# A change to a kernel

A Trainium2 kernel in Tile for eight cores. Each change is traced through the code before it is run; then its result is given, and at the end why.

## The inputs

From the reference program:

~~~python
kernel_name = 'mk_adaln_d1_jaxref_r4_e501ff'
_drawn_inputs = setup_float32
def setup_float32(seed: int=0):
    np.random.seed(seed)
    _w = jnp.asarray
    def _L0_attn_setup():
        import jax, jax.numpy as jnp
        import numpy as np
        N_HEAD = 16
        key = jax.random.key(0)
        k1, k2, k3 = jax.random.split(key, 3)
        B, T, C = (4, 512, 512)
        x = jax.random.normal(k1, (B, T, C), dtype=jnp.float32)
        W_attn = jax.random.normal(k2, (3 * C, C), dtype=jnp.float32) * 0.02
        W_proj = jax.random.normal(k3, (C, C), dtype=jnp.float32) * 0.02
        return {'x': x, 'W_attn': W_attn, 'W_proj': W_proj}
    _L0_attn_in = _L0_attn_setup()
    def _L0_ffn_setup():
        import jax, jax.numpy as jnp
        import numpy as np
        B, P = (32, 64)
        DIMS = [512, 1024, 1024, 512]
        key = jax.random.key(0)
        ks = jax.random.split(key, 7)
        def lin(k, fan_out, fan_in):
            s = 1.0 / np.sqrt(fan_in)
            return jax.random.uniform(k, (fan_out, fan_in), jnp.float32, -s, s)
        return {'classifier_input': jax.random.normal(ks[0], (B, P, DIMS[0]), jnp.float32), 'W1': lin(ks[1], DIMS[1], DIMS[0]), 'b1': jax.random.uniform(ks[2], (DIMS[1],), jnp.float32, -0.02, 0.02), 'W2': lin(ks[3], DIMS[2], DIMS[1]), 'b2': jax.random.uniform(ks[4], (DIMS[2],), jnp.float32, -0.02, 0.02), 'W3': lin(ks[5], DIMS[3], DIMS[2]), 'b3': jax.random.uniform(ks[6], (DIMS[3],), jnp.float32, -0.02, 0.02)}
    _L0_ffn_in = _L0_ffn_setup()
    _L0_c = _w((lambda *s: np.random.randn(*s).astype(np.float32) * 0.05)(8, 512))
    _L0_wmod = _w((lambda *s: np.random.randn(*s).astype(np.float32) * 0.05)(512, 6 * 512) * 512 ** (-0.5))
    _d = {'L0_attn_x': _L0_attn_in['x'], 'L0_attn_W_attn': _L0_attn_in['W_attn'], 'L0_attn_W_proj': _L0_attn_in['W_proj'], 'L0_ffn_W1': _L0_ffn_in['W1'], 'L0_ffn_b1': _L0_ffn_in['b1'], 'L0_ffn_W2': _L0_ffn_in['W2'], 'L0_ffn_b2': _L0_ffn_in['b2'], 'L0_ffn_W3': _L0_ffn_in['W3'], 'L0_ffn_b3': _L0_ffn_in['b3'], 'L0_c': _L0_c, 'L0_wmod': _L0_wmod}
    _x0 = _d['L0_attn_x']
    _d['L0_attn_x'] = jax.random.normal(jax.random.fold_in(jax.random.key(0), 1), (8, 512, 512), dtype=_x0.dtype)
    del _x0
    return _d
def setup_float32(seed=0):
    import zlib
    import numpy as np
    out = dict(_drawn_inputs(seed))
    spreads = {}
    factors = {'L0_attn_W_attn': 8.0,
     'L0_attn_W_proj': 8.0,
     'L0_ffn_W1': 10.56,
     'L0_ffn_b1': 64.0,
     'L0_ffn_b2': 64.0,
     'L0_ffn_b3': 63.723,
     'L0_ffn_W2': 2.973}
    for name, (base, spread) in spreads.items():
        noise = np.random.default_rng([zlib.crc32(name.encode()), seed]).standard_normal(out[name].shape)
        drawn = base * np.exp(spread * noise) if base else spread * noise
        out[name] = jnp.asarray(drawn.astype(out[name].dtype))
    for name, factor in factors.items():
        out[name] = (out[name] * factor).astype(out[name].dtype)
    return out
def setup_inputs():
    return {k: jnp.asarray(v).astype(jnp.bfloat16) for k, v in setup_float32(0).items()}
~~~

## The kernel

This version passes the check below.

~~~python
import concourse.bass as bass
import concourse.tile as tile
from concourse import mybir
from concourse.libnrt import PhysicalAddress, TRN2_NUM_CORES_PER_NODE
from concourse.replica_groups import (
    get_dma_mask_from_physical,
    logical_to_physical_core_id,
)
F32 = mybir.dt.float32
BF16 = mybir.dt.bfloat16
ALU = mybir.AluOpType
ACT = mybir.ActivationFunctionType
AX = mybir.AxisListType
ENG = mybir.EngineType
P = 128
BATCH = ("core_a", "core_b", "hbm")
NG = {0: 4, 1: 2, 2: 1, 3: 1}
SCALE = float(32.0 ** -0.5)
GAP = object()
def input_shard_spec():
    return {
        "L0_attn_x": (BATCH, None, None),
        "L0_c": (BATCH, None),
    }
def rank0_route(arm):
    node, rank = arm.pa.node_id, arm.logical % 8
    mine = arm.logical % TRN2_NUM_CORES_PER_NODE
    phys0 = logical_to_physical_core_id(mine - rank, node)
    me = logical_to_physical_core_id(mine, node)
    target = PhysicalAddress.from_phys(phys0, node_id=node)
    mask = get_dma_mask_from_physical(me, phys0)
    return rank, target.pnc, target.rid, mask
def kernel(tc, ins, outs):
    nc = tc.nc
    x = ins["L0_attn_x"][0]
    c = ins["L0_c"]
    wat, wpr = ins["L0_attn_W_attn"], ins["L0_attn_W_proj"]
    w1, w2, w3 = ins["L0_ffn_W1"], ins["L0_ffn_W2"], ins["L0_ffn_W3"]
    b1, b2, b3 = ins["L0_ffn_b1"], ins["L0_ffn_b2"], ins["L0_ffn_b3"]
    wmod = ins["L0_wmod"]
    out = outs[0]
    V, S, G, T = nc.vector, nc.scalar, nc.gpsimd, nc.tensor
    from contextlib import ExitStack
    with ExitStack() as ctx:
        cp = ctx.enter_context(tc.sbuf_pool(name="const", bufs=1))
        wk = ctx.enter_context(tc.sbuf_pool(name="work", bufs=2))
        ps = ctx.enter_context(tc.psum_pool(name="ps", bufs=5))
        pg = ctx.enter_context(tc.psum_pool(name="pg", bufs=3))
        S.preload_act_table_set("natural_log_exp_and_others")
        x_sb = cp.tile([P, 4, 512], BF16, name="x_sb")
        c_sb = cp.tile([P, 4], BF16, name="c_sb")
        S.dma_start(out=c_sb[:], in_=c[0, :].rearrange("(k p) -> p k", p=P))
        for i in range(4):
            nc.sync.dma_start(out=x_sb[:, i, :], in_=x[i * P:(i + 1) * P, :])
        wm = cp.tile([P, 4, 3072], BF16, name="wm")
        wmr = wmod.rearrange("(k p) j -> p k j", p=P)
        for j in (0, 512):
            nc.sync.dma_start(out=wm[:, :, j:j + 512], in_=wmr[:, :, j:j + 512])
        waT = cp.tile([P, 4, 1536], BF16, name="waT")
        wpT = cp.tile([P, 4, 512], BF16, name="wpT")
        w1T = cp.tile([P, 4, 1024], BF16, name="w1T")
        w2T = cp.tile([P, 8, 1024], BF16, name="w2T")
        w3T = cp.tile([P, 8, 512], BF16, name="w3T")
        for f0, f1 in ((0, 256), (512, 768), (1024, 1536), (256, 512), (768, 1024)):
            nc.sync.dma_start_transpose(out=waT[:, :, f0:f1], in_=wat[f0:f1, :])
        b_sb = cp.tile([20, P], BF16, name="b_sb")
        nc.sync.dma_start(out=b_sb[0:8, :], in_=b1.rearrange("(k p) -> k p", p=P))
        nc.sync.dma_start(out=b_sb[8:16, :], in_=b2.rearrange("(k p) -> k p", p=P))
        nc.sync.dma_start(out=b_sb[16:20, :], in_=b3.rearrange("(k p) -> k p", p=P))
        nc.sync.dma_start(out=wm[:, :, 1024:3072], in_=wmr[:, :, 1024:3072])
        nc.sync.dma_start_transpose(out=wpT[:], in_=wpr[:, :])
        for f in range(2):
            nc.sync.dma_start_transpose(
                out=w1T[:, :, f * 512:(f + 1) * 512], in_=w1[f * 512:(f + 1) * 512, :])
        for f in range(4):
            nc.sync.dma_start_transpose(
                out=w2T[:, :, f * 256:(f + 1) * 256], in_=w2[f * 256:(f + 1) * 256, :])
        for f in range(2):
            nc.sync.dma_start_transpose(
                out=w3T[:, :, f * 256:(f + 1) * 256], in_=w3[f * 256:(f + 1) * 256, :])
        ident = cp.tile([P, P], BF16, name="ident")
        G.memset(ident[:], 0.0)
        G.affine_select(out=ident[:], in_=ident[:], compare_op=ALU.not_equal, fill=1.0,
                        base=0, pattern=[[-1, P]], channel_multiplier=1)
        zero = cp.tile([P, 512], BF16, name="zero")
        V.memset(zero[:], 0.0)
        warm = ps.tile([P, 512], F32, name="warm", tag="s")
        for k in range(20):
            T.matmul(warm[:], lhsT=zero[:, 0:P], rhs=zero[:], start=True, stop=True)
        eps = cp.tile([P, 1], F32, name="eps")
        V.memset(eps[:], 1e-5)
        one = cp.tile([P, 1], F32, name="one")
        V.memset(one[:], 1.0)
        mhalf = cp.tile([P, 4], F32, name="mhalf")
        G.memset(mhalf[:], -0.5)
        ones = cp.tile([P, P], BF16, name="ones")
        V.memset(ones[:], 1.0)
        M = []
        for i in range(4):
            m = cp.tile([P, P], BF16, name=f"M{i}")
            V.memset(m[:], 0.0)
            M.append(m)
        ca = wk.tile([P, 4], F32, name="ca")
        S.activation(ca[:], c_sb[:], ACT.Abs)
        S.activation(ca[:], ca[:], ACT.Exp, scale=-1.0)
        S.activation(ca[:], ca[:], ACT.Ln, bias=one[:])
        th = wk.tile([P, 4], F32, name="th")
        V.scalar_tensor_tensor(out=th[:], in0=c_sb[:], scalar=0.0, in1=ca[:], op0=ALU.min, op1=ALU.subtract)
        S.activation(th[:], th[:], ACT.Exp)
        V.tensor_tensor(out=th[:], in0=th[:], in1=c_sb[:], op=ALU.mult)
        sc = cp.tile([P, 3, 4], BF16, name="sc")
        for q in range(3):
            V.tensor_copy(out=sc[:, q, :], in_=th[:])
            if q < 2:
                V.tensor_tensor(out=th[:], in0=th[:], in1=sc[:, q, :], op=ALU.subtract)
        md = cp.tile([P, 24], F32, name="md")
        def mod_cols(j0, j1):
            mp = pg.tile([P, j1 - j0, 3], F32, name="mp", tag="g")
            for j in range(j0, j1):
                for k in range(4):
                    T.matmul(mp[:, j - j0, :], lhsT=wm[:, k, j * P:(j + 1) * P],
                             rhs=sc[:, :, k], start=(k == 0), stop=(k == 3))
            V.tensor_reduce(out=md[:, j0:j1], in_=mp[:], axis=AX.X, op=ALU.add)
        def layernorm(src, dst, w):
            n = len(src)
            st = wk.tile([P, n, 6], F32, name="st" + w)
            mv = wk.tile([P, n, 2], F32, name="mv" + w)
            for k in range(n):
                V.bn_stats(out=st[:, k, :], in_=src[k])
                V.bn_aggr(out=mv[:, k, :], in_=st[:, k, :])
            rs = wk.tile([P, n], F32, name="rs" + w)
            S.activation(rs[:], mv[:, :, 1], ACT.Ln, bias=eps[:])
            S.activation(rs[:], rs[:], ACT.Exp, scale=-0.5)
            for k in range(n):
                V.tensor_scalar(out=dst[k], in0=src[k], scalar1=mv[:, k, 0:1], scalar2=rs[:, k:k + 1],
                                op0=ALU.subtract, op1=ALU.mult)
        xn = cp.tile([P, 4, 512], BF16, name="xn")
        for i in (0, 2):
            layernorm([x_sb[:, i, :], x_sb[:, i + 1, :]], [xn[:, i, :], xn[:, i + 1, :]], "1")
        mod_cols(0, 8)
        V.tensor_scalar(out=md[:, 4:8], in0=md[:, 4:8], scalar1=1.0, scalar2=None, op0=ALU.add)
        h1T = cp.tile([P, 4, 512], BF16, name="h1T")
        for ct in range(4):
            tp = ps.tile([P, 512], BF16, name="tp", tag="s")
            for i in range(4):
                T.transpose(tp[:, i * P:(i + 1) * P], xn[:, i, ct * P:(ct + 1) * P], ident[:])
            if ct % 2:
                S.activation(h1T[:, ct, :], tp[:], ACT.Identity, bias=md[:, ct:ct + 1], scale=md[:, 4 + ct:5 + ct])
            else:
                V.tensor_scalar(out=h1T[:, ct, :], in0=tp[:], scalar1=md[:, 4 + ct:5 + ct],
                                scalar2=md[:, ct:ct + 1], op0=ALU.mult, op1=ALU.add)
        maskn = cp.tile([P, P], BF16, name="maskn")
        G.memset(maskn[:], 0.0)
        G.affine_select(out=maskn[:], in_=maskn[:], compare_op=ALU.is_ge, fill=-1e30,
                        base=0, pattern=[[-1, P]], channel_multiplier=1)
        maskT = cp.tile([P, P], BF16, name="maskT")
        G.memset(maskT[:], 0.0)
        G.affine_select(out=maskT[:], in_=maskT[:], compare_op=ALU.is_ge, fill=-1e30,
                        base=0, pattern=[[1, P]], channel_multiplier=-1)
        sel4 = cp.tile([P, 4], BF16, name="sel4")
        G.memset(sel4[:], 0.0)
        for r in range(4):
            G.affine_select(out=sel4[:], in_=sel4[:], compare_op=ALU.not_equal, fill=-1.0,
                            base=-32 * r, pattern=[[-1, 4]], channel_multiplier=1)
        sel = cp.tile([P, 4, P], BF16, name="sel")
        G.tensor_copy(out=sel[:], in_=sel4[:, :, None].to_broadcast([P, 4, P]))
        QT = cp.tile([P, 4, 512], BF16, name="QT")
        KT = cp.tile([P, 4, 512], BF16, name="KT")
        vsb = cp.tile([P, 4, 512], BF16, name="vsb")
        def qk(g):
            for ft, dst in ((g, QT), (4 + g, KT)):
                qp = pg.tile([P, 512], F32, name="qp", tag="g")
                for ct in range(4):
                    T.matmul(qp[:], lhsT=waT[:, ct, ft * P:(ft + 1) * P], rhs=h1T[:, ct, :],
                             start=(ct == 0), stop=(ct == 3))
                    if ct < 3:
                        yield 0.27
                evac(dst[:, g, :], qp[:])
                yield 0.27
        def vproj(i):
            vp = pg.tile([P, 512], F32, name="vp", tag="g")
            for ct in range(4):
                T.matmul(vp[:], lhsT=h1T[:, ct, i * P:(i + 1) * P], rhs=waT[:, ct, 1024:1536],
                         start=(ct == 0), stop=(ct == 3))
                if ct < 3:
                    yield 0.27
            evac(vsb[:, i, :], vp[:])
            yield 0.27
        flip = [0]
        def evac(dst, src):
            flip[0] ^= 1
            if flip[0]:
                S.activation(dst, src, ACT.Copy)
            else:
                V.tensor_copy(out=dst, in_=src)
        gb_sb = cp.tile([P, 3, 512], BF16, name="gb_sb")
        wpS = cp.tile([P, 4, 512], BF16, name="wpS")
        w3S = cp.tile([P, 8, 512], BF16, name="w3S")
        w1S = cp.tile([P, 4, 1024], BF16, name="w1S")
        bT = cp.tile([P, 20], F32, name="bT")
        b1T = cp.tile([P, 8], F32, name="b1T")
        def fold_gates():
            bp = pg.tile([P, 20], BF16, name="bp", tag="g")
            T.transpose(bp[:], b_sb[:], ident[0:20, 0:20])
            V.tensor_copy(out=bT[:], in_=bp[:])
            yield 0.1
            for half in (0, 1):
                mp = pg.tile([P, 8, 3], F32, name="mp", tag="g")
                j0 = 8 + 8 * half
                for j in range(j0, j0 + 8):
                    for k in range(4):
                        T.matmul(mp[:, j - j0, :], lhsT=wm[:, k, j * P:(j + 1) * P],
                                 rhs=sc[:, :, k], start=(k == 0), stop=(k == 3))
                    if j % 4 == 3:
                        yield 0.5
                V.tensor_reduce(out=md[:, j0:j0 + 8], in_=mp[:], axis=AX.X, op=ALU.add)
            yield GAP
            V.tensor_scalar(out=md[:, 16:20], in0=md[:, 16:20], scalar1=1.0, scalar2=None, op0=ALU.add)
            gate = cp.tile([P, 12], F32, name="gate")
            md2 = md[:, 8:24].rearrange("p (a b) -> p a b", b=4)[:, 0:4:3, :]
            ab = wk.tile([P, 2, 4], F32, name="ab")
            sg = wk.tile([P, 2, 4], F32, name="sg")
            V.tensor_scalar(out=ab[:], in0=md2, scalar1=-1.0, scalar2=0.25, op0=ALU.mult, op1=ALU.max)
            V.tensor_scalar(out=sg[:], in0=md2, scalar1=0.0, scalar2=2.0, op0=ALU.is_ge, op1=ALU.mult)
            V.tensor_tensor(out=ab[:], in0=ab[:], in1=md2, op=ALU.max)
            V.scalar_tensor_tensor(out=gate[:, 0:8].rearrange("p (a b) -> p a b", b=4), in0=sg[:], scalar=-1.0,
                                   in1=ab[:], op0=ALU.add, op1=ALU.mult)
            V.tensor_tensor(out=gate[:, 8:12], in0=gate[:, 4:8], in1=bT[:, 16:20], op=ALU.mult)
            yield GAP
            dgs = []
            for q in range(3):
                for ct in range(4):
                    dg = wk.tile([P, P], BF16, name="dg", bufs=12)
                    V.tensor_scalar(out=dg[:], in0=ident[:], scalar1=gate[:, q * 4 + ct:q * 4 + ct + 1], scalar2=None, op0=ALU.mult)
                    dgs.append(dg)
                yield GAP
            for q in range(3):
                gp = pg.tile([P, 512], F32, name="gp", tag="g")
                for ct in range(4):
                    T.matmul(gp[:, ct * P:(ct + 1) * P], lhsT=ones[:], rhs=dgs[q * 4 + ct][:], start=True, stop=True)
                S.activation(gb_sb[:, q, :], gp[:], ACT.Copy)
                yield 0.27
                yield GAP
            for ct in range(4):
                V.tensor_tensor(out=wpS[:, ct, :], in0=wpT[:, ct, :], in1=gb_sb[:, 0, :], op=ALU.mult)
        def fold_w1():
            sbr = wk.tile([P, 4], BF16, name="sbr")
            V.tensor_copy(out=sbr[:], in_=md[:, 12:16])
            for k in range(2):
                yield GAP
            b1p = pg.tile([P, 8], F32, name="b1p", tag="g")
            for ft in range(8):
                for ct in range(4):
                    T.matmul(b1p[:, ft:ft + 1], lhsT=w1T[:, ct, ft * P:(ft + 1) * P], rhs=sbr[:, ct:ct + 1],
                             start=(ct == 0), stop=(ct == 3))
                if ft % 4 == 3:
                    yield 0.5
            V.tensor_tensor(out=b1T[:], in0=b1p[:], in1=bT[:, 0:8], op=ALU.add)
            for ct in range(4):
                yield GAP
                V.tensor_scalar(out=w1S[:, ct, :], in0=w1T[:, ct, :], scalar1=md[:, 16 + ct:17 + ct], scalar2=None, op0=ALU.mult)
            for hh in range(2):
                G.tensor_tensor(out=w3S[:, hh * 4:hh * 4 + 4, :], in0=w3T[:, hh * 4:hh * 4 + 4, :],
                                in1=gb_sb[:, 1:2, :].to_broadcast([P, 4, 512]), op=ALU.mult)
        aT = [cp.tile([P, 4, P], BF16, name=f"aT{i}") for i in range(4)]
        def att_scores(i, g0, rs):
            ng = NG[i]
            tiles = {r: ps.tile([P, ng, (i + 1) * P], F32, name="sq", tag="s") for r in rs}
            for r in rs:
                T.matmul(tiles[r][:, :, i * P:(i + 1) * P], lhsT=ident[:], rhs=maskn[:, None, :].to_broadcast([P, ng, P]),
                         start=True, stop=False, skip_group_check=True)
            for gi in range(ng):
                for r in rs:
                    pr = slice(32 * r, 32 * r + 32)
                    T.matmul(tiles[r][:, gi, :], lhsT=QT[pr, g0 + gi, i * P:(i + 1) * P],
                             rhs=KT[pr, g0 + gi, 0:(i + 1) * P], start=False, stop=(gi == ng - 1), skip_group_check=True)
            for r in rs:
                V.tensor_reduce(out=M[i][:, 32 * r + g0:32 * r + g0 + ng], in_=tiles[r][:], axis=AX.X, op=ALU.max)
        def att_max(i):
            mp = ps.tile([P, P], BF16, name="mtp", tag="s")
            T.transpose(mp[:], M[i][:], ident[:])
            mT = wk.tile([P, P], BF16, name="mT", bufs=3)
            V.tensor_copy(out=mT[:], in_=mp[:])
            return mT
        def att_probs(i, g0, mT):
            ng, n = NG[i], i + 1
            tiles = [ps.tile([P, ng, n, P], F32, name="sk", tag="s") for r in range(4)]
            for r in range(4):
                T.matmul(tiles[r][:, :, i, :], lhsT=ident[:], rhs=maskT[:, None, :].to_broadcast([P, ng, P]),
                         start=True, stop=False, skip_group_check=True)
            for gi in range(ng):
                for j in range(n):
                    for r in range(4):
                        pr = slice(32 * r, 32 * r + 32)
                        T.matmul(tiles[r][:, gi, j, :], lhsT=KT[pr, g0 + gi, j * P:(j + 1) * P],
                                 rhs=QT[pr, g0 + gi, i * P:(i + 1) * P],
                                 start=False, stop=False, skip_group_check=True)
            for gi in range(ng):
                for r in range(4):
                    pr = slice(32 * r, 32 * r + 32)
                    T.matmul(tiles[r][:, gi, :, :], lhsT=sel[pr, g0 + gi, :],
                             rhs=mT[pr, None, :].to_broadcast([32, n, P]),
                             start=False, stop=(gi == ng - 1), skip_group_check=True)
            PT = wk.tile([P, 4, ng, n, P], BF16, name="PT")
            for r in range(4):
                S.activation(PT[:, r], tiles[r][:], ACT.Exp, scale=SCALE)
            return PT
        def att_out(i, g0, PT):
            ng, n = NG[i], i + 1
            nsub = min(ng, 2)
            for s0 in range(0, ng, nsub):
                av = pg.tile([P, 2, nsub, P], F32, name="av", tag="g")
                for kind in (1, 0):
                    for gi in range(nsub):
                        for j in range(n):
                            for r in range(4):
                                h = (g0 + s0 + gi) * 4 + r
                                lhsT = ones[:, 0:32] if kind else vsb[:, j, h * 32:(h + 1) * 32]
                                T.matmul(av[32 * r:32 * r + 32, kind, gi, :], lhsT=lhsT,
                                         rhs=PT[:, r, s0 + gi, j, :], start=(j == 0), stop=(j == n - 1))
                rec = wk.tile([P, nsub, P], F32, name="rec")
                S.activation(rec[:], av[:, 1], ACT.Ln)
                S.activation(rec[:], rec[:], ACT.Exp, scale=-1.0)
                V.tensor_tensor(out=aT[i][:, g0 + s0:g0 + s0 + nsub, :], in0=av[:, 0], in1=rec[:], op=ALU.mult)
        res = cp.tile([P, 4, 512], BF16, name="res")
        land = cp.tile([P, 7, 4, 512], BF16, name="land")
        def tail(i):
            yp = pg.tile([P, 512], F32, name="yp", tag="g")
            for ct in range(4):
                T.matmul(yp[:], lhsT=aT[i][:, ct, :], rhs=wpS[:, ct, :], start=(ct == 0), stop=(ct == 3))
            x1 = wk.tile([P, 512], BF16, name="x1")
            V.tensor_tensor(out=x1[:], in0=yp[:], in1=x_sb[:, i, :], op=ALU.add)
            st = wk.tile([P, 6], F32, name="st2")
            V.bn_stats(out=st[:], in_=x1[:])
            mv = wk.tile([P, 2], F32, name="mv2")
            V.bn_aggr(out=mv[:], in_=st[:])
            ve = wk.tile([P, 1], F32, name="ve2")
            V.tensor_scalar(out=ve[:], in0=mv[:, 1:2], scalar1=1e-5, scalar2=None, op0=ALU.add)
            rs = wk.tile([P, 1], F32, name="rs2")
            G.tensor_tensor(out=rs[:], in0=ve[:], in1=mhalf[:, 0:1], op=ALU.pow)
            xb = cp.tile([P, 512], F32, name=f"x1b{i}")
            G.tensor_tensor(out=xb[:], in0=x1[:], in1=gb_sb[:, 2, :], op=ALU.add)
            yield 1.05
            yield GAP
            yield GAP
            xn2 = wk.tile([P, 512], BF16, name="xn2")
            V.tensor_scalar(out=xn2[:], in0=x1[:], scalar1=mv[:, 0:1], scalar2=rs[:], op0=ALU.subtract, op1=ALU.mult)
            tp2 = pg.tile([P, 4, P], BF16, name="tp2", tag="g")
            for ct in range(4):
                T.transpose(tp2[:, ct, :], xn2[:, ct * P:(ct + 1) * P], ident[:])
            h2 = wk.tile([P, 4, P], BF16, name="h2")
            S.activation(h2[:], tp2[:], ACT.Copy)
            yield 0.27
            yield GAP
            g1 = wk.tile([P, 8, P], BF16, name="g1")
            g2 = wk.tile([P, 8, P], BF16, name="g2")
            for w, nk, src, dst, bt, b0 in ((w1S, 4, h2, g1, b1T, 0), (w2T, 8, g1, g2, bT, 8)):
                for f0 in (0, 4):
                    fp = pg.tile([P, 4, P], F32, name="fp", tag="g")
                    for f in range(4):
                        for ct in range(nk):
                            T.matmul(fp[:, f, :], lhsT=w[:, ct, (f0 + f) * P:(f0 + f + 1) * P], rhs=src[:, ct, :],
                                     start=(ct == 0), stop=(ct == nk - 1))
                        if f < 3:
                            yield 0.07 * nk
                    for f in range(4):
                        d, sr = dst[:, f0 + f, :], fp[:, f, :]
                        bias = bt[:, b0 + f0 + f:b0 + f0 + f + 1]
                        if f0:
                            V.tensor_scalar(out=d, in0=sr, scalar1=bias, scalar2=0.0, op0=ALU.add, op1=ALU.max)
                        else:
                            S.activation(d, sr, ACT.Relu, bias=bias)
                    yield 0.07 * nk
                yield GAP
            op = pg.tile([P, 512], F32, name="op", tag="g")
            for ct in range(8):
                T.matmul(op[:], lhsT=g2[:, ct, :], rhs=w3S[:, ct, :], start=(ct == 0), stop=(ct == 7))
                if ct < 7:
                    yield 0.27
            V.tensor_tensor(out=res[:, i, :], in0=op[:], in1=xb[:], op=ALU.add)
            yield 0.27
        queue = []
        def fill(budget):
            while queue and budget > 0:
                c = next(queue[0], None)
                if c is None:
                    queue.pop(0)
                elif c is GAP:
                    return
                else:
                    budget -= c
        def run(gen):
            for _ in gen:
                pass
        steps = [(i, g0) for i in (3, 2, 1, 0) for g0 in range(0, 4, NG[i])]
        need = {g: qk(g) for g in (2, 3)}
        more = {0: [need[2], need[3], fold_gates(), fold_w1()]}
        with tc.manual_schedule(engines={ENG.PE, ENG.Activation, ENG.DVE}):
            run(qk(0))
            att_scores(*steps[0], (0, 1))
            att_scores(*steps[0], (2, 3))
            run(qk(1))
            for i in range(4):
                run(vproj(i))
            for n, st in enumerate(steps):
                nxt = steps[n + 1] if n + 1 < len(steps) else None
                queue.extend(more.get(n, []))
                mT = att_max(st[0])
                fill(0.3)
                PT = att_probs(*st, mT)
                fill(0.6)
                if nxt:
                    if nxt[0] == 3 and nxt[1] in need:
                        run(need[nxt[1]])
                    att_scores(*nxt, (0, 1))
                    fill(0.7)
                    att_scores(*nxt, (2, 3))
                fill(0.5)
                att_out(*st, PT)
                if st[1] + NG[st[0]] == 4:
                    queue.append(tail(st[0]))
                fill(0.5)
            live = list(queue)
            while live:
                for gen in list(live):
                    while True:
                        c = next(gen, None)
                        if c is None:
                            live.remove(gen)
                        if c is None or c is GAP:
                            break
        with tc.collective(replica_groups=[list(range(8))], shared_outs=[land[:]], sems=4) as cc:
            for arm in tc.SwitchCoreId([ENG.Pool, ENG.SP]):
                rank, pnc, rid, mask = rank0_route(arm)
                if rank:
                    for i in range(4):
                        cc.remote_dma(land[:, rank - 1, i, :], res[:, i, :], remote_sem=cc.sems[i],
                                      pid=pnc, routing_id=rid, dma_engine_mask=mask)
                else:
                    cc.wait_entry_barrier(synchronizes=[land[:]])
                    total = 0
                    for r in range(1, 8):
                        src = logical_to_physical_core_id((arm.logical % TRN2_NUM_CORES_PER_NODE) + r, arm.pa.node_id)
                        me = logical_to_physical_core_id(arm.logical % TRN2_NUM_CORES_PER_NODE, arm.pa.node_id)
                        total += get_dma_mask_from_physical(src, me).bit_count()
                    for i in range(4):
                        nc.sync.dma_start(out=out[0, i * P:(i + 1) * P, :], in_=res[:, i, :])
                    for i in range(4):
                        cc.wait_inc(cc.sems[i], total, acquire=[land[:, :, i, :]])
                        nc.sync.dma_start(
                            out=out[1:8, i * P:(i + 1) * P, :].rearrange("b p o -> p b o"), in_=land[:, :, i, :])
~~~

## The check

Each version is built for the chip and then run in the instruction-level simulator with its race detector on. The run must end, and the outputs must be finite and agree with the reference within bounds. A version can fail by a data race, a semaphore race, a deadlock, NaN or inf, wrong values, a read of memory that it has not written, or a refusal by the build. The simulator fills memory that was never written with NaN and refuses most reads of bytes that still belong to an earlier tile. Tile gives a tile its slot at its first write; tiles of one tag take their slots in the order in which the code first writes them, while other ready work may be reordered; a deadlock over slots is found when the kernel is built.

## Change 1, to the kernel above

~~~diff
--- before.py
+++ after.py
@@ -17,6 +17,7 @@
 NG = {0: 4, 1: 2, 2: 1, 3: 1}
 SCALE = float(32.0 ** -0.5)
 GAP = object()
+WARM = True
 def input_shard_spec():
     return {
         "L0_attn_x": (BATCH, None, None),
@@ -187,6 +188,7 @@
             evac(vsb[:, i, :], vp[:])
             yield 0.27
         flip = [0]
+        traced = set()
         def evac(dst, src):
             flip[0] ^= 1
             if flip[0]:
@@ -194,9 +196,6 @@
             else:
                 V.tensor_copy(out=dst, in_=src)
         gb_sb = cp.tile([P, 3, 512], BF16, name="gb_sb")
-        wpS = cp.tile([P, 4, 512], BF16, name="wpS")
-        w3S = cp.tile([P, 8, 512], BF16, name="w3S")
-        w1S = cp.tile([P, 4, 1024], BF16, name="w1S")
         bT = cp.tile([P, 20], F32, name="bT")
         b1T = cp.tile([P, 8], F32, name="b1T")
         def fold_gates():
@@ -242,8 +241,11 @@
                 yield 0.27
                 yield GAP
             for ct in range(4):
-                V.tensor_tensor(out=wpS[:, ct, :], in0=wpT[:, ct, :], in1=gb_sb[:, 0, :], op=ALU.mult)
+                V.tensor_tensor(out=wpT[:, ct, :], in0=wpT[:, ct, :], in1=gb_sb[:, 0, :], op=ALU.mult)
+            traced.add("gates")
         def fold_w1():
+            while "gates" not in traced:
+                yield GAP
             sbr = wk.tile([P, 4], BF16, name="sbr")
             V.tensor_copy(out=sbr[:], in_=md[:, 12:16])
             for k in range(2):
@@ -258,10 +260,11 @@
             V.tensor_tensor(out=b1T[:], in0=b1p[:], in1=bT[:, 0:8], op=ALU.add)
             for ct in range(4):
                 yield GAP
-                V.tensor_scalar(out=w1S[:, ct, :], in0=w1T[:, ct, :], scalar1=md[:, 16 + ct:17 + ct], scalar2=None, op0=ALU.mult)
+                V.tensor_scalar(out=w1T[:, ct, :], in0=w1T[:, ct, :], scalar1=md[:, 16 + ct:17 + ct], scalar2=None, op0=ALU.mult)
             for hh in range(2):
-                G.tensor_tensor(out=w3S[:, hh * 4:hh * 4 + 4, :], in0=w3T[:, hh * 4:hh * 4 + 4, :],
+                G.tensor_tensor(out=w3T[:, hh * 4:hh * 4 + 4, :], in0=w3T[:, hh * 4:hh * 4 + 4, :],
                                 in1=gb_sb[:, 1:2, :].to_broadcast([P, 4, 512]), op=ALU.mult)
+            traced.add("w1")
         aT = [cp.tile([P, 4, P], BF16, name=f"aT{i}") for i in range(4)]
         def att_scores(i, g0, rs):
             ng = NG[i]
@@ -269,25 +272,34 @@
             for r in rs:
                 T.matmul(tiles[r][:, :, i * P:(i + 1) * P], lhsT=ident[:], rhs=maskn[:, None, :].to_broadcast([P, ng, P]),
                          start=True, stop=False, skip_group_check=True)
-            for gi in range(ng):
+            def products():
+                for gi in range(ng):
+                    for r in rs:
+                        pr = slice(32 * r, 32 * r + 32)
+                        T.matmul(tiles[r][:, gi, :], lhsT=QT[pr, g0 + gi, i * P:(i + 1) * P],
+                                 rhs=KT[pr, g0 + gi, 0:(i + 1) * P], start=False, stop=(gi == ng - 1), skip_group_check=True)
+            def maxima():
                 for r in rs:
-                    pr = slice(32 * r, 32 * r + 32)
-                    T.matmul(tiles[r][:, gi, :], lhsT=QT[pr, g0 + gi, i * P:(i + 1) * P],
-                             rhs=KT[pr, g0 + gi, 0:(i + 1) * P], start=False, stop=(gi == ng - 1), skip_group_check=True)
-            for r in rs:
-                V.tensor_reduce(out=M[i][:, 32 * r + g0:32 * r + g0 + ng], in_=tiles[r][:], axis=AX.X, op=ALU.max)
+                    V.tensor_reduce(out=M[i][:, 32 * r + g0:32 * r + g0 + ng], in_=tiles[r][:], axis=AX.X, op=ALU.max)
+            return products, maxima
+        def scores_now(i, g0, rs):
+            for stage in att_scores(i, g0, rs):
+                stage()
         def att_max(i):
-            mp = ps.tile([P, P], BF16, name="mtp", tag="s")
+            mp = pg.tile([P, P], BF16, name="mtp", tag="g")
             T.transpose(mp[:], M[i][:], ident[:])
             mT = wk.tile([P, P], BF16, name="mT", bufs=3)
             V.tensor_copy(out=mT[:], in_=mp[:])
             return mT
-        def att_probs(i, g0, mT):
+        def att_probs(i, g0, mT, ahead=None):
             ng, n = NG[i], i + 1
             tiles = [ps.tile([P, ng, n, P], F32, name="sk", tag="s") for r in range(4)]
             for r in range(4):
                 T.matmul(tiles[r][:, :, i, :], lhsT=ident[:], rhs=maskT[:, None, :].to_broadcast([P, ng, P]),
                          start=True, stop=False, skip_group_check=True)
+            early = att_scores(*ahead) if ahead else ()
+            if early:
+                early[0]()
             for gi in range(ng):
                 for j in range(n):
                     for r in range(4):
@@ -304,10 +316,13 @@
             PT = wk.tile([P, 4, ng, n, P], BF16, name="PT")
             for r in range(4):
                 S.activation(PT[:, r], tiles[r][:], ACT.Exp, scale=SCALE)
+            if early:
+                early[1]()
             return PT
         def att_out(i, g0, PT):
             ng, n = NG[i], i + 1
             nsub = min(ng, 2)
+            last = []
             for s0 in range(0, ng, nsub):
                 av = pg.tile([P, 2, nsub, P], F32, name="av", tag="g")
                 for kind in (1, 0):
@@ -321,40 +336,49 @@
                 rec = wk.tile([P, nsub, P], F32, name="rec")
                 S.activation(rec[:], av[:, 1], ACT.Ln)
                 S.activation(rec[:], rec[:], ACT.Exp, scale=-1.0)
-                V.tensor_tensor(out=aT[i][:, g0 + s0:g0 + s0 + nsub, :], in0=av[:, 0], in1=rec[:], op=ALU.mult)
+                def mult(dst=aT[i][:, g0 + s0:g0 + s0 + nsub, :], av=av, rec=rec):
+                    V.tensor_tensor(out=dst, in0=av[:, 0], in1=rec[:], op=ALU.mult)
+                last.append(mult)
+                if len(last) > 1:
+                    last.pop(0)()
+            return last
         res = cp.tile([P, 4, 512], BF16, name="res")
         land = cp.tile([P, 7, 4, 512], BF16, name="land")
         def tail(i):
+            while "gates" not in traced:
+                yield GAP
             yp = pg.tile([P, 512], F32, name="yp", tag="g")
             for ct in range(4):
-                T.matmul(yp[:], lhsT=aT[i][:, ct, :], rhs=wpS[:, ct, :], start=(ct == 0), stop=(ct == 3))
-            x1 = wk.tile([P, 512], BF16, name="x1")
+                T.matmul(yp[:], lhsT=aT[i][:, ct, :], rhs=wpT[:, ct, :], start=(ct == 0), stop=(ct == 3))
+            x1 = wk.tile([P, 512], BF16, name="x1", bufs=3)
             V.tensor_tensor(out=x1[:], in0=yp[:], in1=x_sb[:, i, :], op=ALU.add)
-            st = wk.tile([P, 6], F32, name="st2")
+            st = wk.tile([P, 6], F32, name="st2", bufs=4)
             V.bn_stats(out=st[:], in_=x1[:])
-            mv = wk.tile([P, 2], F32, name="mv2")
+            mv = wk.tile([P, 2], F32, name="mv2", bufs=4)
             V.bn_aggr(out=mv[:], in_=st[:])
-            ve = wk.tile([P, 1], F32, name="ve2")
+            ve = wk.tile([P, 1], F32, name="ve2", bufs=4)
             V.tensor_scalar(out=ve[:], in0=mv[:, 1:2], scalar1=1e-5, scalar2=None, op0=ALU.add)
-            rs = wk.tile([P, 1], F32, name="rs2")
+            rs = wk.tile([P, 1], F32, name="rs2", bufs=4)
             G.tensor_tensor(out=rs[:], in0=ve[:], in1=mhalf[:, 0:1], op=ALU.pow)
             xb = cp.tile([P, 512], F32, name=f"x1b{i}")
             G.tensor_tensor(out=xb[:], in0=x1[:], in1=gb_sb[:, 2, :], op=ALU.add)
             yield 1.05
             yield GAP
             yield GAP
-            xn2 = wk.tile([P, 512], BF16, name="xn2")
+            xn2 = wk.tile([P, 512], BF16, name="xn2", bufs=3)
             V.tensor_scalar(out=xn2[:], in0=x1[:], scalar1=mv[:, 0:1], scalar2=rs[:], op0=ALU.subtract, op1=ALU.mult)
             tp2 = pg.tile([P, 4, P], BF16, name="tp2", tag="g")
             for ct in range(4):
                 T.transpose(tp2[:, ct, :], xn2[:, ct * P:(ct + 1) * P], ident[:])
-            h2 = wk.tile([P, 4, P], BF16, name="h2")
+            h2 = wk.tile([P, 4, P], BF16, name="h2", bufs=3)
             S.activation(h2[:], tp2[:], ACT.Copy)
             yield 0.27
             yield GAP
-            g1 = wk.tile([P, 8, P], BF16, name="g1")
-            g2 = wk.tile([P, 8, P], BF16, name="g2")
-            for w, nk, src, dst, bt, b0 in ((w1S, 4, h2, g1, b1T, 0), (w2T, 8, g1, g2, bT, 8)):
+            while "w1" not in traced:
+                yield GAP
+            g1 = wk.tile([P, 8, P], BF16, name="g1", bufs=3)
+            g2 = wk.tile([P, 8, P], BF16, name="g2", bufs=3)
+            for w, nk, src, dst, bt, b0 in ((w1T, 4, h2, g1, b1T, 0), (w2T, 8, g1, g2, bT, 8)):
                 for f0 in (0, 4):
                     fp = pg.tile([P, 4, P], F32, name="fp", tag="g")
                     for f in range(4):
@@ -374,52 +398,66 @@
                 yield GAP
             op = pg.tile([P, 512], F32, name="op", tag="g")
             for ct in range(8):
-                T.matmul(op[:], lhsT=g2[:, ct, :], rhs=w3S[:, ct, :], start=(ct == 0), stop=(ct == 7))
+                T.matmul(op[:], lhsT=g2[:, ct, :], rhs=w3T[:, ct, :], start=(ct == 0), stop=(ct == 7))
                 if ct < 7:
                     yield 0.27
             V.tensor_tensor(out=res[:, i, :], in0=op[:], in1=xb[:], op=ALU.add)
             yield 0.27
         queue = []
         def fill(budget):
-            while queue and budget > 0:
-                c = next(queue[0], None)
-                if c is None:
-                    queue.pop(0)
-                elif c is GAP:
-                    return
-                else:
+            for gen in list(queue):
+                while budget > 0:
+                    c = next(gen, None)
+                    if c is None:
+                        queue.remove(gen)
+                    if c is None or c is GAP:
+                        break
                     budget -= c
+                if budget <= 0:
+                    if gen in queue:
+                        queue.remove(gen)
+                        queue.insert(0, gen)
+                    break
+            if budget > 0.2 and WARM:
+                wt = pg.tile([P, 512], F32, name="wt", tag="g")
+                for k in range(int(budget / 0.2)):
+                    T.matmul(wt[:], lhsT=zero[:, 0:P], rhs=zero[:], start=True, stop=True)
         def run(gen):
             for _ in gen:
                 pass
         steps = [(i, g0) for i in (3, 2, 1, 0) for g0 in range(0, 4, NG[i])]
         need = {g: qk(g) for g in (2, 3)}
-        more = {0: [need[2], need[3], fold_gates(), fold_w1()]}
+        vs = [vproj(i) for i in range(4)]
+        queue.extend(vs + [need[2], need[3], fold_gates(), fold_w1()])
         with tc.manual_schedule(engines={ENG.PE, ENG.Activation, ENG.DVE}):
             run(qk(0))
-            att_scores(*steps[0], (0, 1))
-            att_scores(*steps[0], (2, 3))
+            scores_now(*steps[0], range(4))
             run(qk(1))
-            for i in range(4):
-                run(vproj(i))
+            done = []
             for n, st in enumerate(steps):
                 nxt = steps[n + 1] if n + 1 < len(steps) else None
-                queue.extend(more.get(n, []))
+                if nxt and nxt[0] == 3 and nxt[1] in need:
+                    run(need[nxt[1]])
                 mT = att_max(st[0])
-                fill(0.3)
-                PT = att_probs(*st, mT)
+                for f in done:
+                    f()
+                PT = att_probs(*st, mT, (*nxt, (0,)) if nxt else None)
+                if n and st[1] == 0:
+                    queue.append(tail(steps[n - 1][0]))
                 fill(0.6)
                 if nxt:
-                    if nxt[0] == 3 and nxt[1] in need:
-                        run(need[nxt[1]])
-                    att_scores(*nxt, (0, 1))
-                    fill(0.7)
-                    att_scores(*nxt, (2, 3))
-                fill(0.5)
-                att_out(*st, PT)
-                if st[1] + NG[st[0]] == 4:
-                    queue.append(tail(st[0]))
-                fill(0.5)
+                    scores_now(*nxt, (1,))
+                    fill(0.5)
+                    scores_now(*nxt, (2, 3))
+                if n == 0:
+                    for gen in vs:
+                        run(gen)
+                done = att_out(*st, PT)
+                if nxt:
+                    fill(0.4)
+            for f in done:
+                f()
+            queue.append(tail(steps[-1][0]))
             live = list(queue)
             while live:
                 for gen in list(live):
~~~

### Trace

1. The hunks in order.
   - `WARM` and `traced` are Python-side names.
   - `wpS`, `w3S`, `w1S` are removed. The folds now write `wpT`, `w1T`, `w3T` in place.
   - `fold_gates` adds "gates" to `traced`. `fold_w1` waits for it and adds "w1".
   - `att_scores` becomes two closures (products, maxima), with a `scores_now` wrapper.
   - `att_max` moves from ps tag "s" to pg tag "g".
   - `att_probs` opens one score tile of the next step early.
   - `att_out` defers its last multiply.
   - `tail` waits on the flags and raises several `bufs`.
   - `fill` goes round the generators and may write a PSUM tile `wt` (tag "g").
   - The main loop is reordered.

2. In-place weights: does anything need the unscaled bytes after scaling? `b1p` multiplies by unscaled `w1T[:, ct, ...]`. It is written in `fold_w1` before the four `V.tensor_scalar(out=w1T[...], in0=w1T[...])`, so Tile sees a read followed by a write. `wpT` has no reader other than its fold and `tail`. `w3T` is read by the Pool fold and then by `op`. Input and output patterns are identical, so the partial-overlap hazard of the two-port Vector mode in the Trainium skill's VectorE page does not arise. Operands are all SBUF, so Pool is legal here.

3. Could a tail read weights before the scaling is traced? Its first line is `while "gates" not in traced: yield GAP`, and `traced.add("gates")` follows the `wpT` loop. Likewise `while "w1" not in traced` stands before the `w1T` and `b1T` uses, and "w1" is added after the `w3T` fold. Trace order is therefore write, then read. The wait loops yield GAP, so neither `fill` nor the final `live` loop can spin on them.

4. ps slots (five). `att_probs` writes four `sk` tiles with the mask matmul, then the early `sq`, which makes five live. The previous step's four `sq` tiles were all reduced on Vector before `att_max`. `scores_now(*nxt, (1,))` comes after the four Exps and `early[1]()`, so slots return earlier in program order. Tiles (2, 3) make at most three live. The move of `mtp` to pg is what leaves the fifth slot. It fits.

5. Early products read `QT` and `KT` of the next group: who wrote them? At n=0 nxt=(3,1), and `run(qk(1))` precedes. At n=1 nxt=(3,2), and `run(need[2])` is before `att_probs`. At n=2 `need[3]` runs the same way. Later steps reuse complete tiles. `vsb` is finished by `for gen in vs: run(gen)` before the first `att_out`. Generators already exhausted give None in `fill` and are removed.

6. Accumulation bits: the early `sq` starts with `start=True` in its own bank, and `sk` tiles lie in other banks. The PSUM page of the Trainium skill says the start flag clears one bank only, so open groups do not disturb each other. Row tiles r write separate tiles.

7. pg slots (three): can live tiles exceed three? A generator yields GAP only after its PSUM tile is evacuated: `fp` and `tp2` are copied, `mp` reduced, `b1p` added. When the budget runs out inside a tile, the generator goes to the front and is resumed first, so at most one suspended generator holds a tile. The deferred multiply holds one `av`. `att_max` adds `mtp`, giving 1+1+1=3, and `mtp` is copied before `f()`. `run(need[...])` before it also reaches three at most.
   For i=0, `att_out` opens two `av` tiles. The earlier `done` ran after `att_max`, so with one suspended tile the sum is 3. `wt` is written only when budget remains, hence with no generator suspended; with one pending `av` the sum is 2. `if budget > 0.2` makes the matmul count at least one.

8. work slots: `x1`, `h2`, `g1`, `g2` have three buffers and there are four tails. If four tails advanced in lockstep, the fourth `x1` would wait on a later Vector instruction and lock. The fills must be run by hand.
   - n=0: 0.6 advances v0 by three yields; 0.5 ends v0 and starts v1; all vs then run; 0.4 puts q2 at two yields.
   - n=1: q2 is run; q3 reaches seven yields.
   - n=2: q3 is run; fold_gates does 0.1+0.5, 0.5, 0.5.
   - n=3: the last 0.5 and its first GAP, then the gate arithmetic, then the first four `dg`.
   - n=4: tail(3) joins and meets GAP; two `dg` groups, then `gp` 0.
   - n=5: `gp` 1, `gp` 2, then the `wpT` fold and "gates". In that same fill fold_w1 makes `sbr` and tail(3) writes `x1`.
   - n=6: tail(3) takes two GAPs; `b1p` is built.
   - n=7: tail(3) makes `h2`; `w1T` scaling of ct 0 and 1.

9. Continuing.
   - n=8: tail(2) joins; ct 2, and tail(2) writes `x1`. The second fill scales ct 3, folds `w3T` and adds "w1". Tail(3) then starts `g1`.
   - n=9: tail(3) ends `g1`, tail(2) takes its second GAP, tail(3) starts the second layer.
   - n=10: tail(1) joins; tail(3) uses 0.6 and stays suspended with `fp` held. This is the three-slot case of step 7 with two `av`.

10. The `live` loop, order t3, t2, t1, t0.
   - Round 1: t3 ends `g2`; t2 makes `xn2` and `h2`; t1 and t0 write `x1`. Even with t2's `x1` counted, three are live.
   - Round 2: t3 ends; t2 writes `g1`.
   - Round 3: t2 writes `g2`; t1 and t0 make `h2`, so two are live.
   - Round 4: t2 ends; t1 and t0 write `g1`.
   Nothing reaches four, so the stagger answers the question. `st2`, `mv2`, `ve2`, `rs2` have four buffers.

11. Deferred multiply: `dst`, `av`, `rec` are bound as defaults, so no late binding. `rec` has two buffers; i=0 makes two and the previous one is consumed first. Does each tail see a full `aT[i]`? tail(3), tail(2) and tail(1) are appended after `for f in done: f()` of the following step, and tail(0) after the closing loop. Yes.

12. `wt` reads `zero`, memset early, and nobody reads `wt`, as `warm` is likewise unread; its release follows its matmuls. Space: 4+8+8 KiB per partition go away and about 7 KiB of extra buffers arrive, so it shrinks.

13. Weighing: nothing followed to a failure. The riskiest new access is the fourth tail against three-deep work tags and the three-slot pg pool at n=10. It is closed by the stagger counted in steps 8 to 10 and by the rule that GAP comes after evacuation. The residual risk is a deadlock over slots if allocation is stricter than a free pool. The forecast is a pass.

Verdict before the run: it passes the check (chance of passing: 86 in 100).

### Result

The version passed the check.

## Why change 1 passed

A near version deadlocked:

~~~text
concourse.bass_interp.DeadlockException: Deadlock detected!
Tile mv2_1756 (needed by I-1757, InstBNStatsAggregate from kernel.py::351) is waiting for a slot of tag 'mv2' (without tag= or offset=, a tile's tag is its name) of pool 'work' (bufs=2); all of that tag's slots are held by mv2_1563, mv2_1739.
If the tiles on a line above must be live at the same time, raise bufs= for their tag or give some of them another tag.
Core 0, ins I-1759, InstTensorScalarPtr from kernel.py::353 deadlocked waiting for instruction I-1757, InstBNStatsAggregate from kernel.py::351 to complete in instruction I-1759
[cut]
~~~

From that version to this one (the hunks that bear on the fault; 3 others are left out):

~~~diff
--- before.py
+++ after.py
@@ -242,5 +243,8 @@
             for ct in range(4):
                 V.tensor_tensor(out=wpT[:, ct, :], in0=wpT[:, ct, :], in1=gb_sb[:, 0, :], op=ALU.mult)
+            traced.add("gates")
         def fold_w1():
+            while "gates" not in traced:
+                yield GAP
             sbr = wk.tile([P, 4], BF16, name="sbr")
             V.tensor_copy(out=sbr[:], in_=md[:, 12:16])
@@ -341,4 +346,6 @@
         land = cp.tile([P, 7, 4, 512], BF16, name="land")
         def tail(i):
+            while "gates" not in traced:
+                yield GAP
             yp = pg.tile([P, 512], F32, name="yp", tag="g")
             for ct in range(4):
@@ -346,11 +353,11 @@
             x1 = wk.tile([P, 512], BF16, name="x1", bufs=3)
             V.tensor_tensor(out=x1[:], in0=yp[:], in1=x_sb[:, i, :], op=ALU.add)
-            st = wk.tile([P, 6], F32, name="st2")
+            st = wk.tile([P, 6], F32, name="st2", bufs=4)
             V.bn_stats(out=st[:], in_=x1[:])
-            mv = wk.tile([P, 2], F32, name="mv2")
+            mv = wk.tile([P, 2], F32, name="mv2", bufs=4)
             V.bn_aggr(out=mv[:], in_=st[:])
-            ve = wk.tile([P, 1], F32, name="ve2")
+            ve = wk.tile([P, 1], F32, name="ve2", bufs=4)
             V.tensor_scalar(out=ve[:], in0=mv[:, 1:2], scalar1=1e-5, scalar2=None, op0=ALU.add)
-            rs = wk.tile([P, 1], F32, name="rs2")
+            rs = wk.tile([P, 1], F32, name="rs2", bufs=4)
             G.tensor_tensor(out=rs[:], in0=ve[:], in1=mhalf[:, 0:1], op=ALU.pow)
             xb = cp.tile([P, 512], F32, name=f"x1b{i}")
@@ -405,4 +414,9 @@
                         break
                     budget -= c
+                if budget <= 0:
+                    if gen in queue:
+                        queue.remove(gen)
+                        queue.insert(0, gen)
+                    break
             if budget > 0.2 and WARM:
                 wt = pg.tile([P, 512], F32, name="wt", tag="g")
~~~

The easiest place to break was the `mv2` tag. A tail writes `mv` with `V.bn_aggr` and reads it last in the `xn2` instruction, two `yield GAP` later. Under `manual_schedule`, Vector keeps the code's order. If more tails write `mv` before the earliest `xn2` than the tag has slots, the build deadlocks, because the `xn2` that would free a slot stands behind the waiting write.

The near version shows this: `mv2_1756` waits while `mv2_1563` and `mv2_1739` hold both slots (`bufs=2`). Its `fill` never moved the generator that used up the budget to the front of the queue. By hand, tail(2) writes `mv` in n=9, and tail(3) then uses the remaining budgets. In the `live` loop tail(2) takes only its first GAP before tail(1) and tail(0) write theirs. The pairing of ids with tails is likely; the message prints only ids.

Now `bufs=4` gives each of the four tails its own slot, which closes the case in any order. With the waits on "gates" and "w1", tail(2) starts at n=8 by hand, and `queue.insert(0, gen)` lets it take both GAPs by n=9, so its `xn2` precedes tail(1)'s `mv`. Two slots would then suffice by hand (not run).

The near version also lacked `while "gates" not in traced`. By hand, its tail(3) traced `yp` at n=4, before `wpT` was scaled. The deadlock hid that fault (not run).

On a chip. No chip run of this version is shown, and a pass in the simulator leaves that open.

The trace in hindsight. Steps 8 to 10 decided it. Their yields and GAPs recount correctly, and `st2`, `mv2`, `ve2`, `rs2` close on four buffers for four tails. Step 7's rule that the suspended generator goes first is the other half.

Step 4 is false in "The move of `mtp` to pg is what leaves the fifth slot": the last reader of `mtp`, `V.tensor_copy(out=mT[:], in_=mp[:])`, stands before the `sk` tiles, so five slots would serve either way.

The pass settles step 13's doubt about a deadlock over slots in the build. No step rested on left-out lines.

To carry over. When several generators are interleaved on an in-order engine, count, for each tag, how many write their tile before the earliest one's last reader is traced, and compare that with `bufs`. A change in the order in which a budget reaches the generators changes that count.
